# A change to a kernel

A Trainium2 kernel in raw Bass. Each change is traced through the code before it is run; then its result is given, and at the end why.

## The inputs

From the reference program:

~~~python
kernel_name = 'mk_lm_tower_d1_tok_ids1024_r4_67f6c7'
~~~

The reference program's inputs, by name, type and shape:

~~~text
x: int32 [64, 128]
L0_tok_domain_map: int32 [50257]
L0_tok_emb_table: float32 [50257, 256]
L0_tok_W_exp: float32 [8, 32, 256]
L0_tok_W_proj: float32 [8, 256, 32]
L0_attn_beta: float32 [16]
L0_attn_Wq: float32 [256, 256]
L0_attn_bq: float32 [256]
L0_attn_Wk: float32 [256, 256]
L0_attn_bk: float32 [256]
L0_attn_Wv: float32 [256, 256]
L0_attn_bv: float32 [256]
L0_attn_Wo: float32 [256, 256]
L0_attn_bo: float32 [256]
L0_ffn_Wg: float32 [256, 8]
L0_ffn_bg: float32 [8]
L0_ffn_We: float32 [256, 256]
L0_ffn_be: float32 [256]
~~~

## The kernel

This version passes the check below.

~~~python
import concourse.bass as bass
from concourse import mybir
from contextlib import ExitStack
FP32 = mybir.dt.float32
BF16 = mybir.dt.bfloat16
FP32R = mybir.dt.float32r
INT32 = mybir.dt.int32
ALU = mybir.AluOpType
ACT = mybir.ActivationFunctionType
AX = mybir.AxisListType
SEQ, BATCH = 64, 128
DIM = 256
VOCAB = 50257
N_DOM, EXPAND = 8, 32
HEADS, D_HEAD = 16, 16
DILATION = 4
N_EXP = 8
LN_EPS = 1e-5
TOKENS = SEQ * BATCH
TILE = 128
CHUNK = 2 * TILE
N_CHUNK = TOKENS // CHUNK
BLOCK = 32
BLOCKS = TILE // BLOCK
HALVES = DIM // 128
QUAD_HEADS = HEADS // 4
C_IDENT, C_MASK, C_SLOT, C_DOMAIN, C_END = 0, 128, 160, 164, 166
class Chunk:
    def __init__(self, offset, j=None):
        self.par = offset % 2
        self.quad = offset % 4
        self.k = offset if j is None else 4 * j + offset
        self.pair = offset // 2 if j is None else 2 * j + offset // 2
IDS_LAG, LAST_LAG = -2, 5
LOOP_FROM, LOOP_TO = 10, 30
def run_steps(engine, step):
    def peeled(n):
        step(lambda lag: Chunk(n - lag) if 0 <= n - lag < N_CHUNK else None)
    for n in range(LOOP_FROM):
        peeled(n)
    with engine.Fori(0, (LOOP_TO - LOOP_FROM) // 4) as j:
        for s in range(4):
            step(lambda lag: Chunk(LOOP_FROM + s - lag, j))
    for n in range(LOOP_TO, N_CHUNK + LAST_LAG):
        peeled(n)
def is_first(c):
    return isinstance(c.k, int) and c.k == 0
def wait_past(engine, sem, count):
    if not isinstance(count, int) or count > 0:
        engine.wait_ge(sem, count)
def at_most_all(count, per_chunk=1):
    return min(count, per_chunk * N_CHUNK) if isinstance(count, int) else count
def build_lm_tower(nc, ids, domain_map, emb_table, w_exp, w_proj, wq, wk, wv, wo, bo, wg, bg, we, be,
                   columns, consts, out):
    ctx = ExitStack()
    with ctx:
        def sb(name, shape, dt=FP32):
            return ctx.enter_context(nc.sbuf_tensor(name, shape, dt))
        def sem(name):
            return ctx.enter_context(nc.semaphore(name))
        const_sb = sb("const_sb", [128, C_END])
        ident = const_sb[:, C_IDENT:C_IDENT + 128]
        causal = const_sb[:, C_MASK:C_MASK + BLOCK]
        slot_mask = const_sb[:, C_SLOT:C_SLOT + 4]
        row_domain = const_sb[:, C_DOMAIN:C_DOMAIN + 2]
        ident_bf = sb("ident_bf", [128, 128], BF16)
        ones_bf = sb("ones_bf", [128, 128], BF16)
        w_exp_sb = sb("w_exp_sb", [128, HALVES, DIM])
        w_proj_sb = sb("w_proj_sb", [128, HALVES, DIM])
        wq_sb = sb("wq_sb", [128, HALVES, DIM])
        wk_sb = sb("wk_sb", [128, HALVES, DIM])
        wv_sb = sb("wv_sb", [128, HALVES, DIM])
        wo_sb = sb("wo_sb", [128, HALVES, DIM])
        wf_sb = sb("wf_sb", [128, HALVES, DIM + N_EXP])
        columns_sb = sb("columns_sb", [128, 4, HALVES])
        bq_sb, bk_sb, bv_sb, beta_sb = (columns_sb[:, n, :] for n in range(4))
        q_scale = sb("q_scale", [128, HALVES])
        q_bias = sb("q_bias", [128, HALVES])
        N_BIAS = 2 * DIM + N_EXP
        parts_of = {name: [sb(f"{name}_{part}", [128, HALVES, width], FP32R) for part in ("hi", "lo")]
                    for name, width in (("w_exp", DIM), ("w_proj", DIM), ("wq", DIM), ("wk", DIM), ("wv", DIM), ("wo", DIM), ("wf", DIM + N_EXP))}
        bias_row = sb("bias_row", [1, N_BIAS])
        bias_rest = sb("bias_rest", [1, N_BIAS])
        bias_rest2 = sb("bias_rest2", [1, N_BIAS])
        bo_sb = sb("bo_sb", [128, DIM])
        bias_parts = sb("bias_parts", [128, N_BIAS], BF16)
        minus_half = sb("minus_half", [128, 2])
        minus_one = sb("minus_one", [128, 2])
        eps = sb("eps", [128, 2])
        def pair(name, shape, dt=FP32):
            return [sb(f"{name}{p}", shape, dt) for p in range(2)]
        id_sb = pair("id_sb", [128, 2], INT32)
        dom_int = pair("dom_int", [128, 2], INT32)
        dom_bf = pair("dom_bf", [128, 2], BF16)
        def four(name, shape, dt=FP32):
            return [sb(f"{name}{p}", shape, dt) for p in range(4)]
        base = pair("base", [128, 2, DIM])
        base_hi = pair("base_hi", [128, HALVES, CHUNK], FP32R)
        base_lo = pair("base_lo", [128, HALVES, CHUNK], FP32R)
        dom_row = pair("dom_row", [128, CHUNK])
        expert_t = pair("expert_t", [128, HALVES, CHUNK])
        expert_hi = pair("expert_hi", [128, HALVES, CHUNK], FP32R)
        expert_lo = pair("expert_lo", [128, HALVES, CHUNK], FP32R)
        h1 = four("h1", [128, 2, DIM])
        h1_bo = four("h1_bo", [128, 2, DIM])
        xn1 = pair("xn1", [128, 2, DIM])
        xn1_hi = pair("xn1_hi", [128, HALVES, CHUNK], FP32R)
        xn1_lo = pair("xn1_lo", [128, HALVES, CHUNK], FP32R)
        q_t = pair("q_t", [128, HALVES, CHUNK])
        k_t = pair("k_t", [128, HALVES, CHUNK])
        k_slots = pair("k_slots", [128, HALVES, 4, CHUNK])
        v_diag = pair("v_diag", [128, 2, BLOCKS, 4, D_HEAD + 1, 4])
        scores = pair("scores", [128, 16, BLOCK])
        shifted = pair("shifted", [128, 16, BLOCK])
        probs = pair("probs", [128, 16, BLOCK])
        probs_t = [[sb(f"probs_t{p}{t}", [128, 16, BLOCK]) for t in range(2)] for p in range(2)]
        score_max = pair("score_max", [128, 16])
        prob_inv = pair("prob_inv", [128, 2, HEADS])
        context = pair("context", [128, 2, HEADS, D_HEAD])
        ctx_hi = pair("ctx_hi", [128, HALVES, CHUNK], FP32R)
        ctx_lo = pair("ctx_lo", [128, HALVES, CHUNK], FP32R)
        h2 = four("h2", [128, 2, DIM])
        xn2 = pair("xn2", [128, 2, DIM])
        xn2_hi = pair("xn2_hi", [128, HALVES, CHUNK], FP32R)
        xn2_lo = pair("xn2_lo", [128, HALVES, CHUNK], FP32R)
        out_sb = pair("out_sb", [128, 2, DIM])
        gate_max = pair("gate_max", [128, 2])
        gate_shift = pair("gate_shift", [128, 2, N_EXP])
        gate_exp = pair("gate_exp", [128, 2, N_EXP])
        gate_sum = pair("gate_sum", [128, 2])
        gate_best = pair("gate_best", [128, 2])
        ln = []
        for w in (1, 2):
            ln.append(dict(
                raw=pair(f"ln{w}_raw", [128, 2, 6]), stat=pair(f"ln{w}_stat", [128, 2, 2]),
                var=pair(f"ln{w}_var", [128, 2]), rstd=pair(f"ln{w}_rstd", [128, 2]),
                mr=pair(f"ln{w}_mr", [128, 2]), shift=pair(f"ln{w}_shift", [128, 2])))
        ps = ctx.enter_context(nc.psum_tensor("ps", [128, 8, 512], FP32))
        def halves(bank):
            return ps[:, bank, :].rearrange("p (a n) -> p a n", a=2)
        ps_ctx = ps[:, 0:2, 0:HEADS * (D_HEAD + 1)].rearrange("p t (m e) -> p t m e", m=HEADS)
        ps_bo = ps[:, 0, 0:DIM]
        ps_ctx_t, ps_xn2_t = halves(0), halves(1)
        ps_base_t, ps_attn = halves(2), halves(2)
        ps_k = halves(3)
        ps_scores = [ps[:, bank, :].rearrange("p (m t) -> p m t", t=BLOCK) for bank in (3, 2)]
        ps_ffn = ps[:, 4:6, 0:DIM + N_EXP]
        ps_dom, ps_expert = ps[:, 4, 0:CHUNK], halves(5)
        ps_v = halves(6)
        ps_wo_bv = ps[0:1, 6, 0:DIM]
        ps_q, ps_xn1_t, ps_tok = halves(7), halves(7), halves(7)
        s_consts, s_wexp, s_wproj, s_qkvw, s_wof, s_rows, s_columns = (
            sem(n) for n in ("consts_in", "wexp_in", "wproj_in", "qkv_weights_in", "wo_wffn_in", "bias_rows_in",
                             "columns_in"))
        s_passed = sem("passed")
        s_setup_v, s_setup_g, s_setup_a, s_setup_p = (sem(n) for n in ("setup_vector", "setup_pool", "setup_act",
                                                                       "setup_pe"))
        v_diag_cleared, weights_hi, weights_lo = (sem(n) for n in ("v_diag_cleared", "weights_hi", "weights_lo"))
        ids_in, base_in, dom_in, out_stored = ([sem(f"{n}{p}") for p in range(2)]
                                               for n in ("ids_in", "base_in", "dom_in", "out_stored"))
        dom_cast = sem("dom_cast")
        base_turned, dom_spread, expert_done, tok_done, xn1_turned = (
            sem(n) for n in ("base_turned", "dom_spread", "expert_done", "tok_done", "xn1_turned"))
        q_done, k_done, v_done, ctx_done, ctx_turned, attn_done, xn2_turned, ffn_done = (
            sem(n) for n in ("q_done", "k_done", "v_done", "ctx_done", "ctx_turned", "attn_done", "xn2_turned",
                             "ffn_done"))
        scores_done, scores_masked, max_done, scores_shifted, exp_done, probs_turned = (
                [sem(f"{n}{t}") for t in range(2)]
                for n in ("scores_done", "scores_masked", "max_done", "scores_shifted", "exp_done",
                          "probs_turned"))
        base_hi_saved, dom_saved, expert_hi_saved, xn1_saved, xn1_hi_saved, k_saved, q_saved, v_saved, ctx_hi_saved, xn2_saved, \
            xn2_hi_saved, gate_exp_done = (
                sem(n) for n in ("base_hi_saved", "dom_saved", "expert_hi_saved", "xn1_saved", "xn1_hi_saved", "k_saved", "q_saved",
                                 "v_saved", "ctx_hi_saved", "xn2_saved", "xn2_hi_saved", "gate_exp_done"))
        base_lo_saved, expert_masked, h1_saved, xn1_lo_saved, k_spread, inv_done, ctx_saved, ctx_lo_saved, h2_saved, xn2_lo_saved, gate_max_done, \
            gate_shifted, gate_sum_done, gate_ready, out_saved = (
                sem(n) for n in ("base_lo_saved", "expert_masked", "h1_saved", "xn1_lo_saved", "k_spread", "inv_done", "ctx_saved", "ctx_lo_saved",
                                 "h2_saved", "xn2_lo_saved", "gate_max_done", "gate_shifted", "gate_sum_done",
                                 "gate_ready", "out_saved"))
        ln_raw = [sem(f"ln{w}_raw_done") for w in (1, 2)]
        ln_stat = [sem(f"ln{w}_stat_done") for w in (1, 2)]
        expert_lo_saved, h1_bo_saved = sem("expert_lo_saved"), sem("h1_bo_saved")
        ln_var = [sem(f"ln{w}_var_done") for w in (1, 2)]
        ln_rstd = [sem(f"ln{w}_rstd_done") for w in (1, 2)]
        ln_mr = [sem(f"ln{w}_mr_done") for w in (1, 2)]
        ln_shift = [sem(f"ln{w}_shift_done") for w in (1, 2)]
        def stand_alone(engine, c):
            if not isinstance(c.k, int):
                engine.sem_inc(s_passed, 1)
        ids_by_chunk = ids.rearrange("(c p) t -> c p t", p=128)
        out_by_chunk = out.rearrange("(c t p) f -> c p t f", t=2, p=128)
        block = ctx.enter_context(nc.Block())
        @block.sync
        def _(sp):
            def load_ids(c):
                wait_past(sp, base_in[c.par], 32 * c.pair)
                wait_past(sp, dom_in[c.par], 32 * c.pair)
                stand_alone(sp, c)
                sp.dma_start(id_sb[c.par][:, :], ids_by_chunk[c.k]).then_inc(ids_in[c.par], 16)
            load_ids(Chunk(0))
            load_ids(Chunk(1))
            sp.dma_start(const_sb[:, :], consts).then_inc(s_consts, 16)
            sp.dma_start(columns_sb[:, :, :], columns).then_inc(s_columns, 16)
            sp.dma_start(w_exp_sb[:, :, :], w_exp.rearrange("(a p) m -> p a m", p=128)).then_inc(s_wexp, 16)
            sp.dma_start(w_proj_sb[:, :, :], w_proj.rearrange("(a p) m -> p a m", p=128)).then_inc(s_wproj, 16)
            sp.wait_ge(base_in[0], 32)
            for w, dst in ((wq, wq_sb), (wk, wk_sb), (wv, wv_sb)):
                sp.dma_start(dst[:, :, :], w.rearrange("(a p) m -> p a m", p=128)).then_inc(s_qkvw, 16)
            sp.dma_start(wo_sb[:, :, :], wo.rearrange("(a p) m -> p a m", p=128)).then_inc(s_wof, 16)
            sp.dma_start(wf_sb[:, :, 0:DIM], we.rearrange("(a p) m -> p a m", p=128)).then_inc(s_wof, 16)
            sp.dma_start(wf_sb[:, :, DIM:], wg.rearrange("(a p) m -> p a m", p=128)).then_inc(s_wof, 16)
            for b, at, n in ((bo, 0, DIM), (be, DIM, DIM), (bg, 2 * DIM, N_EXP)):
                sp.dma_start(bias_row[0:1, at:at + n], b.rearrange("(a n) -> a n", a=1)).then_inc(s_rows, 16)
            def step(chunk_of):
                if (c := chunk_of(IDS_LAG)) is not None:
                    load_ids(c)
                if (c := chunk_of(LAST_LAG)) is not None:
                    sp.wait_ge(out_saved, 2 * c.k + 2)
                    stand_alone(sp, c)
                    sp.dma_start(out_by_chunk[c.k], out_sb[c.par][:, :, :]).then_inc(out_stored[c.par], 16)
            run_steps(sp, step)
            for p in range(2):
                sp.wait_ge(out_stored[p], 16 * (N_CHUNK // 2))
        @block.gpsimd
        def _(pool):
            def gather(c):
                pool.wait_ge(ids_in[c.par], 16 * c.pair + 16)
                wait_past(pool, h1_saved, c.k - 1)
                wait_past(pool, dom_cast, c.k - 1)
                stand_alone(pool, c)
                for t in range(2):
                    pool.indirect_dma_start(base[c.par][:, t, :], None, emb_table,
                                            bass.IndirectOffsetOnAxis(id_sb[c.par][:, t:t + 1], 0))\
                        .then_inc(base_in[c.par], 16)
                for t in range(2):
                    pool.indirect_dma_start(dom_int[c.par][:, t:t + 1], None, domain_map,
                                            bass.IndirectOffsetOnAxis(id_sb[c.par][:, t:t + 1], 0))\
                        .then_inc(dom_in[c.par], 16)
            def cast_domains(c):
                pool.wait_ge(dom_in[c.par], 32 * c.pair + 32)
                wait_past(pool, dom_spread, c.k - 1)
                stand_alone(pool, c)
                pool.tensor_copy(dom_bf[c.par][:, :], dom_int[c.par][:, :]).then_inc(dom_cast, 1)
            def layernorm_scalars(w, c):
                L, p = ln[w], c.par
                pool.wait_ge(ln_stat[w], c.k + 1)
                wait_past(pool, xn1_saved if w == 0 else xn2_saved, c.k - 1)
                pool.tensor_tensor(L["var"][p][:, :], L["stat"][p][:, :, 1], eps[:, :], ALU.add)\
                    .then_inc(ln_var[w], 1)
                pool.wait_ge(ln_var[w], c.k + 1)
                pool.tensor_tensor(L["rstd"][p][:, :], L["var"][p][:, :], minus_half[:, :], ALU.pow)\
                    .then_inc(ln_rstd[w], 1)
                pool.wait_ge(ln_rstd[w], c.k + 1)
                pool.tensor_tensor(L["mr"][p][:, :], L["stat"][p][:, :, 0], L["rstd"][p][:, :], ALU.mult)\
                    .then_inc(ln_mr[w], 1)
                pool.wait_ge(ln_mr[w], c.k + 1)
                pool.tensor_tensor(L["shift"][p][:, :], L["mr"][p][:, :], minus_one[:, :], ALU.mult)\
                    .then_inc(ln_shift[w], 1)
            def save_expert_lo(c):
                pool.wait_ge(expert_hi_saved, c.k + 1)
                wait_past(pool, tok_done, c.k - 1)
                pool.tensor_tensor(expert_lo[c.par][:, :, :], expert_t[c.par][:, :, :],
                                   expert_hi[c.par][:, :, :].bitcast(FP32), ALU.subtract)\
                    .then_inc(expert_lo_saved, 1)
            def add_output_bias(c):
                pool.wait_ge(h1_saved, c.k + 1)
                if is_first(c):
                    pool.wait_ge(s_setup_a, 2)
                wait_past(pool, h2_saved, c.k - 3)
                pool.tensor_tensor(h1_bo[c.quad][:, :, :], h1[c.quad][:, :, :],
                                   bo_sb[:, :].unsqueeze(1).to_broadcast([128, 2, DIM]), ALU.add)\
                    .then_inc(h1_bo_saved, 1)
            def shift_scores(c, t):
                pool.wait_ge(max_done[t], c.k + 1)
                wait_past(pool, exp_done[t], c.k)
                pool.tensor_tensor(shifted[t][:, :, :], scores[t][:, :, :],
                                   score_max[t][:, :].unsqueeze(2).to_broadcast([128, 16, BLOCK]),
                                   ALU.subtract).then_inc(scores_shifted[t], 1)
            for tile, value in ((minus_half, -0.5), (minus_one, -1.0), (eps, LN_EPS)):
                pool.memset(tile[:, :], value).then_inc(s_setup_g, 1)
            pool.wait_ge(s_setup_g, 3)
            def step(chunk_of):
                if (c := chunk_of(4)) is not None:
                    shift_scores(c, 0)
                if (c := chunk_of(1)) is not None:
                    cast_domains(c)
                if (c := chunk_of(4)) is not None:
                    add_output_bias(c)
                    shift_scores(c, 1)
                if (c := chunk_of(2)) is not None:
                    layernorm_scalars(0, c)
                if (c := chunk_of(0)) is not None:
                    gather(c)
                if (c := chunk_of(1)) is not None:
                    save_expert_lo(c)
                if (c := chunk_of(5)) is not None:
                    layernorm_scalars(1, c)
            run_steps(pool, step)
        @block.scalar
        def _(act):
            act.wait_ge(s_columns, 16)
            act.activation(q_scale[:, :], beta_sb[:, :], ACT.Exp, scale=-1.0).then_inc(s_setup_a, 1)
            def round_weights(names, sbs, arrived, count):
                act.wait_ge(arrived, count)
                for name, w_sb in zip(names, sbs):
                    act.activation(parts_of[name][0][:, :, :], w_sb[:, :, :], ACT.Copy).then_inc(weights_hi, 1)
            round_weights(("w_exp",), (w_exp_sb,), s_wexp, 16)
            round_weights(("w_proj",), (w_proj_sb,), s_wproj, 16)
            def save_domains(c):
                act.wait_ge(dom_spread, c.k + 1)
                wait_past(act, expert_masked, c.k - 1)
                act.activation(dom_row[c.par][:, :], ps_dom, ACT.Copy).then_inc(dom_saved, 1)
            def normalise(w, c, src, dst, saved, turned):
                L, p = ln[w], c.par
                act.wait_ge(ln_shift[w], c.k + 1)
                wait_past(act, turned, c.k - 1)
                for t in range(2):
                    last = act.activation(dst[p][:, t, :], src[:, t, :], ACT.Identity,
                                          scale=L["rstd"][p][:, t:t + 1], bias=L["shift"][p][:, t:t + 1])
                last.then_inc(saved, 1)
            def save_hi(c, psum, hi, produced, saved, used):
                act.wait_ge(produced, c.k + 1)
                wait_past(act, used, c.k - 1)
                act.activation(hi[c.par][:, :, :], psum, ACT.Copy).then_inc(saved, 1)
            def save_expert_hi(c):
                act.wait_ge(expert_masked, c.k + 1)
                wait_past(act, tok_done, c.k - 1)
                act.activation(expert_hi[c.par][:, :, :], expert_t[c.par][:, :, :], ACT.Copy)\
                   .then_inc(expert_hi_saved, 1)
            def save_output_bias():
                act.wait_ge(s_setup_p, 2)
                act.activation(bo_sb[:, :], ps_bo, ACT.Copy).then_inc(s_setup_a, 1)
            def gate_exponentials(c):
                act.wait_ge(gate_shifted, c.k + 1)
                wait_past(act, gate_sum_done, c.k - 1)
                act.activation(gate_exp[c.par][:, :, :], gate_shift[c.par][:, :, :], ACT.Exp)\
                   .then_inc(gate_exp_done, 1)
            def save_k(c):
                act.wait_ge(k_done, c.k + 1)
                wait_past(act, k_spread, c.k - 1)
                for a in range(HALVES):
                    last = act.activation(k_t[c.par][:, a, :], ps_k[:, a, :], ACT.Identity,
                                          bias=bk_sb[:, a:a + 1])
                last.then_inc(k_saved, 1)
            def save_q(c):
                act.wait_ge(q_done, c.k + 1)
                if is_first(c):
                    act.wait_ge(s_setup_v, 3)
                for t in range(2):
                    wait_past(act, scores_done[t], c.k - 1)
                for a in range(HALVES):
                    last = act.activation(q_t[c.par][:, a, :], ps_q[:, a, :], ACT.Identity,
                                          scale=q_scale[:, a:a + 1], bias=q_bias[:, a:a + 1])
                last.then_inc(q_saved, 1)
            def save_v_diagonal(c):
                act.wait_ge(v_done, c.k + 1)
                wait_past(act, ctx_done, c.k - 1)
                if isinstance(c.k, int) and c.k < 2:
                    act.wait_ge(v_diag_cleared, 2 * c.k + 2)
                for b in range(BLOCKS):
                    for u in range(4):
                        last = act.activation(v_diag[c.par][32 * u:32 * u + 32, :, b, u, 0:D_HEAD, :],
                                              ps_v[32 * b:32 * b + 32, :, 64 * u:64 * u + 64]
                                              .rearrange("p t (d i) -> p t d i", i=4), ACT.Copy)
                last.then_inc(v_saved, 1)
            def exponentials(c, t):
                act.wait_ge(scores_shifted[t], c.k + 1)
                wait_past(act, probs_turned[t], c.k)
                act.activation(probs[t][:, :, :], shifted[t][:, :, :], ACT.Exp).then_inc(exp_done[t], 1)
            def step(chunk_of):
                if (c := chunk_of(5)) is not None:
                    normalise(1, c, h2[c.quad], xn2, xn2_saved, xn2_turned)
                if (c := chunk_of(2)) is not None:
                    save_k(c)
                if (c := chunk_of(0)) is not None:
                    save_hi(c, ps_base_t, base_hi, base_turned, base_hi_saved, expert_done)
                if (c := chunk_of(4)) is not None:
                    save_hi(c, ps_ctx_t, ctx_hi, ctx_turned, ctx_hi_saved, attn_done)
                if (c := chunk_of(0)) is not None:
                    save_domains(c)
                    if is_first(c):
                        round_weights(("wq", "wk", "wv"), (wq_sb, wk_sb, wv_sb), s_qkvw, 16 * 3)
                if (c := chunk_of(5)) is not None:
                    save_hi(c, ps_xn2_t, xn2_hi, xn2_turned, xn2_hi_saved, ffn_done)
                if (c := chunk_of(3)) is not None:
                    exponentials(c, 0)
                    exponentials(c, 1)
                if (c := chunk_of(2)) is not None:
                    save_q(c)
                if (c := chunk_of(1)) is not None:
                    normalise(0, c, h1[c.quad], xn1, xn1_saved, xn1_turned)
                if (c := chunk_of(0)) is not None:
                    save_expert_hi(c)
                if (c := chunk_of(1)) is not None:
                    save_hi(c, ps_xn1_t, xn1_hi, xn1_turned, xn1_hi_saved, v_done)
                if (c := chunk_of(2)) is not None:
                    save_v_diagonal(c)
                if (c := chunk_of(5)) is not None:
                    gate_exponentials(c)
                if (c := chunk_of(1)) is not None:
                    if is_first(c):
                        round_weights(("wo", "wf"), (wo_sb, wf_sb), s_wof, 16 * 3)
                if (c := chunk_of(2)) is not None:
                    if is_first(c):
                        save_output_bias()
            run_steps(act, step)
        @block.vector
        def _(dve):
            dve.wait_ge(s_consts, 16)
            dve.tensor_copy(ident_bf[:, :], ident)
            dve.memset(ones_bf[:, :], 1.0)
            dve.memset(bias_parts[:, :], 0.0).then_inc(s_setup_v, 1)
            dve.wait_ge(s_setup_a, 1)
            dve.tensor_scalar(q_scale[:, :], q_scale[:, :], float(D_HEAD) ** -0.5, None, ALU.mult)\
               .then_inc(s_setup_v, 1)
            dve.wait_ge(s_setup_v, 2)
            dve.tensor_tensor(q_bias[:, :], bq_sb[:, :], q_scale[:, :], ALU.mult).then_inc(s_setup_v, 1)
            def split_biases():
                dve.wait_ge(s_setup_p, 1)
                dve.wait_ge(s_rows, 16 * 3)
                dve.tensor_tensor(bias_row[0:1, 0:DIM], ps_wo_bv, bias_row[0:1, 0:DIM], ALU.add)\
                   .then_inc(s_setup_v, 1)
                dve.wait_ge(s_setup_v, 4)
                dve.tensor_copy(bias_parts[0:1, :], bias_row[0:1, :]).then_inc(s_setup_v, 1)
                dve.wait_ge(s_setup_v, 5)
                dve.tensor_tensor(bias_rest[0:1, :], bias_row[0:1, :], bias_parts[0:1, :], ALU.subtract)\
                   .then_inc(s_setup_v, 1)
                dve.wait_ge(s_setup_v, 6)
                dve.tensor_copy(bias_parts[32:33, :], bias_rest[0:1, :])
                dve.tensor_copy(bias_row[0:1, :].bitcast(BF16)[:, 0:N_BIAS], bias_rest[0:1, :])\
                   .then_inc(s_setup_v, 1)
                dve.wait_ge(s_setup_v, 7)
                dve.tensor_tensor(bias_rest2[0:1, :], bias_rest[0:1, :],
                                  bias_row[0:1, :].bitcast(BF16)[:, 0:N_BIAS], ALU.subtract)\
                   .then_inc(s_setup_v, 1)
                dve.wait_ge(s_setup_v, 8)
                dve.tensor_copy(bias_parts[64:65, :], bias_rest2[0:1, :]).then_inc(s_setup_v, 1)
            def split_weights(names, sbs, done_before):
                for n, (name, w_sb) in enumerate(zip(names, sbs)):
                    hi, lo = parts_of[name]
                    dve.wait_ge(weights_hi, done_before + n + 1)
                    dve.tensor_tensor(lo[:, :, :], w_sb[:, :, :], hi[:, :, :].bitcast(FP32), ALU.subtract)\
                       .then_inc(weights_lo, 1)
            def clear_v_diagonal(p):
                dve.memset(v_diag[p][:, :, :, :, :, :], 0.0).then_inc(v_diag_cleared, 1)
                dve.wait_ge(v_diag_cleared, 2 * p + 1)
                for u in range(4):
                    last = dve.memset(v_diag[p][32 * u:32 * u + 32, :, :, u, D_HEAD, :], 1.0)
                last.then_inc(v_diag_cleared, 1)
            clear_v_diagonal(0)
            split_weights(("w_exp",), (w_exp_sb,), 0)
            def save_lo(c, psum, hi, lo, hi_saved, saved, used):
                dve.wait_ge(hi_saved, c.k + 1)
                wait_past(dve, used, c.k - 1)
                dve.tensor_tensor(lo[c.par][:, :, :], psum, hi[c.par][:, :, :].bitcast(FP32), ALU.subtract)\
                   .then_inc(saved, 1)
            def statistics(w, c, src):
                L, p = ln[w], c.par
                dve.wait_ge(h1_saved if w == 0 else h2_saved, c.k + 1)
                wait_past(dve, ln_shift[w], c.k - 1)
                for t in range(2):
                    last = dve.bn_stats(L["raw"][p][:, t, :], src[:, t, :])
                last.then_inc(ln_raw[w], 1)
                dve.wait_ge(ln_raw[w], c.k + 1)
                stand_alone(dve, c)
                for t in range(2):
                    last = dve.bn_aggr(L["stat"][p][:, t, :], L["raw"][p][:, t, :])
                last.then_inc(ln_stat[w], 1)
            def mask_experts(c):
                dve.wait_ge(expert_done, c.k + 1)
                dve.wait_ge(dom_saved, c.k + 1)
                wait_past(dve, expert_lo_saved, c.k - 1)
                for a in range(HALVES):
                    last = dve.scalar_tensor_tensor(expert_t[c.par][:, a, :], dom_row[c.par][:, :],
                                                    row_domain[:, a:a + 1], ps_expert[:, a, :],
                                                    ALU.is_equal, ALU.mult)
                last.then_inc(expert_masked, 1)
            def first_residual(c):
                dve.wait_ge(tok_done, c.k + 1)
                dve.wait_ge(base_in[c.par], 32 * c.pair + 32)
                wait_past(dve, xn1_saved, c.k - 3)
                wait_past(dve, h1_bo_saved, c.k - 3)
                dve.scalar_tensor_tensor(h1[c.quad][:, :, :], ps_tok, 0.1, base[c.par][:, :, :],
                                         ALU.mult, ALU.add).then_inc(h1_saved, 1)
            def second_residual(c):
                dve.wait_ge(attn_done, c.k + 1)
                dve.wait_ge(h1_bo_saved, c.k + 1)
                wait_past(dve, xn2_saved, c.k - 3)
                wait_past(dve, out_saved, 2 * c.k - 6)
                dve.tensor_tensor(h2[c.quad][:, :, :], ps_attn, h1_bo[c.quad][:, :, :], ALU.add)\
                   .then_inc(h2_saved, 1)
            def spread_k(c):
                dve.wait_ge(k_saved, c.k + 1)
                for t in range(2):
                    wait_past(dve, scores_done[t], c.k - 1)
                for i in range(4):
                    last = dve.tensor_scalar(k_slots[c.par][:, :, i, :], k_t[c.par][:, :, :],
                                             slot_mask[:, i:i + 1], None, ALU.mult)
                last.then_inc(k_spread, 1)
            def mask_scores(c, t):
                dve.wait_ge(scores_done[t], c.k + 1)
                wait_past(dve, scores_shifted[t], c.k)
                dve.tensor_tensor(scores[t][:, :, :], ps_scores[t],
                                  causal.unsqueeze(1).to_broadcast([128, 16, BLOCK]), ALU.add)\
                   .then_inc(scores_masked[t], 1)
            def take_max(c, t):
                dve.wait_ge(scores_masked[t], c.k + 1)
                dve.tensor_reduce(score_max[t][:, :], scores[t][:, :, :], AX.X, ALU.max)\
                   .then_inc(max_done[t], 1)
            def turn_probs(c, t):
                dve.wait_ge(exp_done[t], c.k + 1)
                wait_past(dve, ctx_done, c.k - 1)
                dve.transpose(probs_t[c.par][t][:, :, :], probs[t][:, :, :]).then_inc(probs_turned[t], 1)
            def divide_context(c):
                dve.wait_ge(ctx_done, c.k + 1)
                wait_past(dve, ctx_turned, c.k - 1)
                dve.reciprocal(prob_inv[c.par][:, :, :], ps_ctx[:, :, :, D_HEAD]).then_inc(inv_done, 1)
                dve.wait_ge(inv_done, c.k + 1)
                dve.tensor_tensor(context[c.par][:, :, :, :], ps_ctx[:, :, :, 0:D_HEAD],
                                  prob_inv[c.par][:, :, :].unsqueeze(3).to_broadcast([128, 2, HEADS, D_HEAD]),
                                  ALU.mult).then_inc(ctx_saved, 1)
            def shift_gate(c):
                dve.wait_ge(ffn_done, c.k + 1)
                wait_past(dve, gate_exp_done, c.k - 1)
                dve.tensor_reduce(gate_max[c.par][:, :], ps_ffn[:, :, DIM:], AX.X, ALU.max)\
                   .then_inc(gate_max_done, 1)
                dve.wait_ge(gate_max_done, c.k + 1)
                dve.tensor_tensor(gate_shift[c.par][:, :, :], ps_ffn[:, :, DIM:],
                                  gate_max[c.par][:, :].unsqueeze(2).to_broadcast([128, 2, N_EXP]),
                                  ALU.subtract).then_inc(gate_shifted, 1)
            def best_probability(c):
                dve.wait_ge(gate_exp_done, c.k + 1)
                wait_past(dve, out_saved, 2 * c.k - 2)
                dve.tensor_reduce(gate_sum[c.par][:, :], gate_exp[c.par][:, :, :], AX.X, ALU.add)\
                   .then_inc(gate_sum_done, 1)
                dve.wait_ge(gate_sum_done, c.k + 1)
                dve.reciprocal(gate_best[c.par][:, :], gate_sum[c.par][:, :]).then_inc(gate_ready, 1)
            def final_residual(c):
                dve.wait_ge(gate_ready, c.k + 1)
                wait_past(dve, out_stored[c.par], 16 * c.pair)
                for t in range(2):
                    dve.scalar_tensor_tensor(out_sb[c.par][:, t, :], ps_ffn[:, t, 0:DIM],
                                             gate_best[c.par][:, t:t + 1], h2[c.quad][:, t, :],
                                             ALU.mult, ALU.add).then_inc(out_saved, 1)
            def step(chunk_of):
                if (c := chunk_of(0)) is not None:
                    save_lo(c, ps_base_t, base_hi, base_lo, base_hi_saved, base_lo_saved, expert_done)
                if (c := chunk_of(4)) is not None:
                    save_lo(c, ps_ctx_t, ctx_hi, ctx_lo, ctx_hi_saved, ctx_lo_saved, attn_done)
                if (c := chunk_of(2)) is not None:
                    spread_k(c)
                if (c := chunk_of(3)) is not None:
                    turn_probs(c, 0)
                if (c := chunk_of(5)) is not None:
                    save_lo(c, ps_xn2_t, xn2_hi, xn2_lo, xn2_hi_saved, xn2_lo_saved, ffn_done)
                if (c := chunk_of(3)) is not None:
                    turn_probs(c, 1)
                if (c := chunk_of(0)) is not None:
                    if is_first(c):
                        split_weights(("w_proj",), (w_proj_sb,), 1)
                    mask_experts(c)
                    if is_first(c):
                        split_weights(("wq", "wk", "wv"), (wq_sb, wk_sb, wv_sb), 2)
                if (c := chunk_of(4)) is not None:
                    second_residual(c)
                if (c := chunk_of(2)) is not None:
                    mask_scores(c, 0)
                if (c := chunk_of(1)) is not None:
                    save_lo(c, ps_xn1_t, xn1_hi, xn1_lo, xn1_hi_saved, xn1_lo_saved, v_done)
                if (c := chunk_of(4)) is not None:
                    statistics(1, c, h2[c.quad])
                if (c := chunk_of(5)) is not None:
                    shift_gate(c)
                if (c := chunk_of(2)) is not None:
                    take_max(c, 0)
                if (c := chunk_of(5)) is not None:
                    best_probability(c)
                if (c := chunk_of(3)) is not None:
                    divide_context(c)
                if (c := chunk_of(2)) is not None:
                    mask_scores(c, 1)
                    take_max(c, 1)
                if (c := chunk_of(5)) is not None:
                    final_residual(c)
                if (c := chunk_of(0)) is not None:
                    first_residual(c)
                    statistics(0, c, h1[c.quad])
                    if is_first(c):
                        clear_v_diagonal(1)
                if (c := chunk_of(1)) is not None:
                    if is_first(c):
                        split_weights(("wo", "wf"), (wo_sb, wf_sb), 5)
                        split_biases()
            run_steps(dve, step)
        @block.tensor
        def _(pe):
            def turn(src, dst, sem_done):
                for a in range(HALVES):
                    for t in range(2):
                        last = pe.transpose(dst[:, a, t * TILE:(t + 1) * TILE],
                                            src[:, t, a * 128:(a + 1) * 128], ident)
                last.then_inc(sem_done, 1)
            def features_out(dst, weight, src_hi, src_lo, sem_done):
                w_hi, w_lo = weight
                passes = ((w_hi, src_hi), (w_hi, src_lo), (w_lo, src_hi))
                for m in range(HALVES):
                    for a in range(HALVES):
                        for n, (w, src) in enumerate(passes):
                            last = pe.matmul(dst[:, m, :], w[:, a, m * 128:(m + 1) * 128], src[:, a, :],
                                             start=(a == 0 and n == 0), stop=(a == HALVES - 1 and n == 2))
                last.then_inc(sem_done, 1)
            def tokens_out(dst, weight, src_hi, src_lo, sem_done, bias=None):
                w_hi, w_lo = weight
                passes = ((src_hi, w_hi), (src_hi, w_lo), (src_lo, w_hi))
                for t in range(2):
                    for a in range(HALVES):
                        for n, (src, w) in enumerate(passes):
                            last = pe.matmul(dst[:, t, :], src[:, a, t * TILE:(t + 1) * TILE], w[:, a, :],
                                             start=(a == 0 and n == 0),
                                             stop=(a == HALVES - 1 and n == 2 and bias is None))
                    if bias is not None:
                        last = pe.matmul(dst[:, t, :], ones_bf[:, :], bias, start=False, stop=True)
                last.then_inc(sem_done, 1)
            def turn_base(c):
                if is_first(c):
                    pe.wait_ge(s_consts, 16)
                pe.wait_ge(base_in[c.par], 32 * c.pair + 32)
                wait_past(pe, base_lo_saved, c.k)
                wait_past(pe, scores_masked[1], c.k - 2)
                wait_past(pe, h2_saved, c.k - 4)
                turn(base[c.par], ps_base_t, base_turned)
            def spread_domains(c):
                if is_first(c):
                    pe.wait_ge(s_setup_v, 1)
                pe.wait_ge(dom_cast, c.k + 1)
                wait_past(pe, dom_saved, c.k)
                wait_past(pe, out_saved, 2 * c.k - 10)
                for t in range(2):
                    last = pe.matmul(ps_dom[:, t * TILE:(t + 1) * TILE],
                                     dom_bf[c.par][:, t:t + 1].to_broadcast([128, 128]), ident_bf[:, :],
                                     start=True, stop=True)
                last.then_inc(dom_spread, 1)
            def expert_product(c):
                if is_first(c):
                    pe.wait_ge(weights_lo, 1)
                pe.wait_ge(base_lo_saved, c.k + 1)
                wait_past(pe, expert_masked, c.k)
                wait_past(pe, out_saved, 2 * c.k - 10)
                features_out(ps_expert, parts_of["w_exp"], base_hi[c.par], base_lo[c.par], expert_done)
            def token_projection(c):
                if is_first(c):
                    pe.wait_ge(weights_lo, 2)
                pe.wait_ge(expert_lo_saved, c.k + 1)
                wait_past(pe, h1_saved, c.k)
                wait_past(pe, q_saved, c.k - 1)
                wait_past(pe, xn1_lo_saved, c.k)
                tokens_out(ps_tok, parts_of["w_proj"], expert_hi[c.par], expert_lo[c.par], tok_done)
            def turn_xn1(c):
                pe.wait_ge(xn1_saved, c.k + 1)
                wait_past(pe, xn1_lo_saved, c.k)
                wait_past(pe, q_saved, c.k)
                pe.wait_ge(h1_saved, c.k + 1)
                turn(xn1[c.par], ps_xn1_t, xn1_turned)
            def k_product(c):
                if is_first(c):
                    pe.wait_ge(weights_lo, 5)
                pe.wait_ge(xn1_lo_saved, c.k + 1)
                wait_past(pe, k_saved, c.k)
                wait_past(pe, scores_masked[0], c.k)
                features_out(ps_k, parts_of["wk"], xn1_hi[c.par], xn1_lo[c.par], k_done)
            def q_product(c):
                pe.wait_ge(xn1_lo_saved, c.k + 1)
                wait_past(pe, q_saved, c.k)
                pe.wait_ge(h1_saved, at_most_all(c.k + 2))
                features_out(ps_q, parts_of["wq"], xn1_hi[c.par], xn1_lo[c.par], q_done)
            def v_product(c):
                if is_first(c):
                    pe.wait_ge(s_setup_v, 4)
                pe.wait_ge(xn1_lo_saved, c.k + 1)
                wait_past(pe, v_saved, c.k)
                tokens_out(ps_v, parts_of["wv"], xn1_hi[c.par], xn1_lo[c.par], v_done)
            def score_product(c, t):
                pe.wait_ge(q_saved, c.k + 1)
                pe.wait_ge(k_spread, c.k + 1)
                wait_past(pe, scores_masked[t], c.k)
                if t == 0:
                    pe.wait_ge(k_saved, c.k + 1)
                else:
                    pe.wait_ge(base_lo_saved, at_most_all(c.k + 3))
                    wait_past(pe, h2_saved, c.k - 1)
                stand_alone(pe, c)
                for b in range(BLOCKS):
                    cols = slice(t * TILE + b * BLOCK, t * TILE + (b + 1) * BLOCK)
                    for u in range(4):
                        rows = slice(64 * (u % 2), 64 * (u % 2) + 64)
                        last = pe.matmul(ps_scores[t][32 * u:32 * u + 32, 4 * b:4 * b + 4, :],
                                         q_t[c.par][rows, u // 2, cols],
                                         k_slots[c.par][rows, u // 2, :, cols], start=True, stop=True)
                last.then_inc(scores_done[t], 1)
            def context_product(c):
                if is_first(c):
                    pe.wait_ge(s_setup_a, 2)
                pe.wait_ge(v_saved, c.k + 1)
                for t in range(2):
                    pe.wait_ge(probs_turned[t], c.k + 1)
                wait_past(pe, ctx_saved, c.k)
                wait_past(pe, ctx_lo_saved, c.k)
                wait_past(pe, xn2_lo_saved, c.k - 1)
                for t in range(2):
                    for i in range(4):
                        for b in range(BLOCKS):
                            last = pe.matmul(ps_ctx[32 * b:32 * b + 32, t, 4 * i:4 * i + 4, :],
                                             probs_t[c.par][t][:, 4 * b + i, :],
                                             v_diag[c.par][:, t, b, :, :, i], start=True, stop=True)
                last.then_inc(ctx_done, 1)
            def turn_context(c):
                pe.wait_ge(ctx_saved, c.k + 1)
                wait_past(pe, ctx_lo_saved, c.k)
                turn(context[c.par][:, :, :, :].rearrange("p t m d -> p t (m d)"), ps_ctx_t, ctx_turned)
            def output_product(c):
                if is_first(c):
                    pe.wait_ge(weights_lo, 6)
                pe.wait_ge(ctx_lo_saved, c.k + 1)
                wait_past(pe, h2_saved, c.k)
                pe.wait_ge(scores_masked[1], at_most_all(c.k + 2))
                pe.wait_ge(base_lo_saved, at_most_all(c.k + 5))
                tokens_out(ps_attn, parts_of["wo"], ctx_hi[c.par], ctx_lo[c.par], attn_done)
            def turn_xn2(c):
                pe.wait_ge(xn2_saved, c.k + 1)
                wait_past(pe, xn2_lo_saved, c.k)
                pe.wait_ge(ctx_saved, at_most_all(c.k + 2))
                turn(xn2[c.par], ps_xn2_t, xn2_turned)
            def feed_forward(c):
                if is_first(c):
                    pe.wait_ge(weights_lo, 7)
                pe.wait_ge(xn2_lo_saved, c.k + 1)
                wait_past(pe, out_saved, 2 * c.k)
                pe.wait_ge(dom_saved, at_most_all(c.k + 6))
                pe.wait_ge(expert_masked, at_most_all(c.k + 6))
                tokens_out(ps_ffn, parts_of["wf"], xn2_hi[c.par], xn2_lo[c.par], ffn_done,
                           bias_parts[:, DIM:])
            def add_up_v_bias():
                pe.wait_ge(s_columns, 16)
                pe.wait_ge(s_wof, 16 * 3)
                for a in range(HALVES):
                    last = pe.matmul(ps_wo_bv, bv_sb[:, a:a + 1], wo_sb[:, a, :],
                                     start=(a == 0), stop=(a == HALVES - 1))
                last.then_inc(s_setup_p, 1)
            def spread_output_bias():
                pe.wait_ge(s_setup_v, 9)
                pe.matmul(ps_bo, ones_bf[:, :], bias_parts[:, 0:DIM], start=True, stop=True)\
                  .then_inc(s_setup_p, 1)
            def step(chunk_of):
                if (c := chunk_of(2)) is not None:
                    k_product(c)
                if (c := chunk_of(1)) is not None:
                    token_projection(c)
                if (c := chunk_of(4)) is not None:
                    turn_context(c)
                if (c := chunk_of(5)) is not None:
                    turn_xn2(c)
                if (c := chunk_of(0)) is not None:
                    turn_base(c)
                if (c := chunk_of(2)) is not None:
                    v_product(c)
                if (c := chunk_of(0)) is not None:
                    spread_domains(c)
                if (c := chunk_of(2)) is not None:
                    q_product(c)
                if (c := chunk_of(4)) is not None:
                    output_product(c)
                if (c := chunk_of(0)) is not None:
                    expert_product(c)
                if (c := chunk_of(2)) is not None:
                    score_product(c, 0)
                if (c := chunk_of(1)) is not None:
                    turn_xn1(c)
                if (c := chunk_of(5)) is not None:
                    feed_forward(c)
                if (c := chunk_of(3)) is not None:
                    context_product(c)
                if (c := chunk_of(2)) is not None:
                    score_product(c, 1)
                if (c := chunk_of(1)) is not None:
                    if is_first(c):
                        add_up_v_bias()
                if (c := chunk_of(2)) is not None:
                    if is_first(c):
                        spread_output_bias()
            run_steps(pe, step)
def lay_out_constants():
    import numpy as np
    c = np.zeros((128, C_END), np.float32)
    p = np.arange(128)
    c[:, C_IDENT:C_IDENT + 128] = np.eye(128)
    query, key = (p % BLOCK)[:, None], np.arange(BLOCK)[None, :]
    seen = (query // 16 == key // 16) & (key <= query)
    c[:, C_MASK:C_MASK + BLOCK] = np.where(seen, 0.0, -1e30)
    c[:, C_SLOT:C_SLOT + 4] = (p // D_HEAD % 4)[:, None] == np.arange(4)[None, :]
    c[:, C_DOMAIN:C_DOMAIN + 2] = (p[:, None] + 128 * np.arange(2)[None, :]) // EXPAND
    return c
def kernel(**inputs):
    import numpy as np
    import concourse.bacc as bacc
    from concourse.bass_utils import run_bass_kernel_spmd
    a = {k: np.asarray(v) for k, v in inputs.items()}
    order = a["x"].reshape(SEQ // DILATION, DILATION, BATCH).transpose(2, 1, 0).reshape(N_CHUNK, 2, 128)
    in_ctx_order = a["L0_attn_Wo"].T.reshape(4, 4, D_HEAD, DIM).transpose(1, 0, 2, 3).reshape(DIM, DIM)
    bv_in_ctx_order = a["L0_attn_bv"].reshape(4, 4, D_HEAD).transpose(1, 0, 2).reshape(DIM)
    wv_in_quad_order = a["L0_attn_Wv"].T.reshape(DIM, 4, 4, D_HEAD).transpose(0, 1, 3, 2).reshape(DIM, DIM)
    per_feature = [a["L0_attn_bq"], a["L0_attn_bk"], bv_in_ctx_order, np.repeat(a["L0_attn_beta"], D_HEAD)]
    arrays = {
        "ids": order.transpose(0, 2, 1).reshape(N_CHUNK * 128, 2),
        "domain_map": a["L0_tok_domain_map"].reshape(VOCAB, 1),
        "emb_table": a["L0_tok_emb_table"],
        "w_exp": a["L0_tok_W_exp"].reshape(DIM, DIM).T,
        "w_proj": a["L0_tok_W_proj"].transpose(0, 2, 1).reshape(DIM, DIM),
        "wq": a["L0_attn_Wq"].T, "wk": a["L0_attn_Wk"].T, "wv": wv_in_quad_order, "wo": in_ctx_order,
        "columns": np.stack([x.reshape(HALVES, 128).T for x in per_feature], 1),
        "bo": a["L0_attn_bo"],
        "wg": a["L0_ffn_Wg"], "bg": a["L0_ffn_bg"], "we": a["L0_ffn_We"], "be": a["L0_ffn_be"],
        "consts": lay_out_constants(),
    }
    arrays = {k: np.ascontiguousarray(v) for k, v in arrays.items()}
    nc = bacc.Bacc("TRN2", target_bir_lowering=False, num_devices=1)
    args = {k: nc.dram_tensor(k, v.shape, mybir.dt.from_np(v.dtype), kind="ExternalInput").ap()
            for k, v in arrays.items()}
    out = nc.dram_tensor("out", (TOKENS, DIM), FP32, kind="ExternalOutput").ap()
    build_lm_tower(nc, out=out, **args)
    r = run_bass_kernel_spmd(nc, [arrays], core_ids=[0])
    got = np.asarray(r.results[0]["out"])
    return got.reshape(BATCH, DILATION, SEQ // DILATION, DIM).transpose(2, 1, 0, 3).reshape(SEQ, BATCH, DIM)
~~~

## The check

Each version is built for the chip and then run in the instruction-level simulator with its race detector on. The run must end, and the outputs must be finite and agree with the reference within bounds. A version can fail by a data race, a semaphore race, a deadlock, NaN or inf, wrong values, a read of memory that it has not written, or a refusal by the build. The simulator fills memory that was never written with NaN and refuses most reads of bytes that still belong to an earlier tile.

## Change 1, to the kernel above

~~~diff
--- before.py
+++ after.py
@@ -139,7 +139,7 @@
         def halves(bank):
             return ps[:, bank, :].rearrange("p (a n) -> p a n", a=2)
         ps_ctx = ps[:, 0:2, 0:HEADS * (D_HEAD + 1)].rearrange("p t (m e) -> p t m e", m=HEADS)
-        ps_bo = ps[:, 0, 0:DIM]
+        ps_bo, ps_wo_bv = ps[:, 0, 0:DIM], ps[0:1, 1, 0:DIM]
         ps_ctx_t, ps_xn2_t = halves(0), halves(1)
         ps_base_t, ps_attn = halves(2), halves(2)
         ps_k = halves(3)
@@ -147,7 +147,6 @@
         ps_ffn = ps[:, 4:6, 0:DIM + N_EXP]
         ps_dom, ps_expert = ps[:, 4, 0:CHUNK], halves(5)
         ps_v = halves(6)
-        ps_wo_bv = ps[0:1, 6, 0:DIM]
         ps_q, ps_xn1_t, ps_tok = halves(7), halves(7), halves(7)
         s_consts, s_wexp, s_wproj, s_qkvw, s_wof, s_rows, s_columns = (
             sem(n) for n in ("consts_in", "wexp_in", "wproj_in", "qkv_weights_in", "wo_wffn_in", "bias_rows_in",
@@ -387,6 +386,9 @@
                     exponentials(c, 1)
                 if (c := chunk_of(2)) is not None:
                     save_q(c)
+                if (c := chunk_of(3)) is not None:
+                    if is_first(c):
+                        save_output_bias()
                 if (c := chunk_of(1)) is not None:
                     normalise(0, c, h1[c.quad], xn1, xn1_saved, xn1_turned)
                 if (c := chunk_of(0)) is not None:
@@ -400,9 +402,6 @@
                 if (c := chunk_of(1)) is not None:
                     if is_first(c):
                         round_weights(("wo", "wf"), (wo_sb, wf_sb), s_wof, 16 * 3)
-                if (c := chunk_of(2)) is not None:
-                    if is_first(c):
-                        save_output_bias()
             run_steps(act, step)
         @block.vector
         def _(dve):
@@ -585,9 +584,10 @@
                 if (c := chunk_of(0)) is not None:
                     first_residual(c)
                     statistics(0, c, h1[c.quad])
+                if (c := chunk_of(1)) is not None:
                     if is_first(c):
                         clear_v_diagonal(1)
-                if (c := chunk_of(1)) is not None:
+                if (c := chunk_of(2)) is not None:
                     if is_first(c):
                         split_weights(("wo", "wf"), (wo_sb, wf_sb), 5)
                         split_biases()
@@ -674,8 +674,6 @@
                 pe.wait_ge(h1_saved, at_most_all(c.k + 2))
                 features_out(ps_q, parts_of["wq"], xn1_hi[c.par], xn1_lo[c.par], q_done)
             def v_product(c):
-                if is_first(c):
-                    pe.wait_ge(s_setup_v, 4)
                 pe.wait_ge(xn1_lo_saved, c.k + 1)
                 wait_past(pe, v_saved, c.k)
                 tokens_out(ps_v, parts_of["wv"], xn1_hi[c.par], xn1_lo[c.par], v_done)
@@ -773,6 +771,9 @@
                     expert_product(c)
                 if (c := chunk_of(2)) is not None:
                     score_product(c, 0)
+                if (c := chunk_of(3)) is not None:
+                    if is_first(c):
+                        spread_output_bias()
                 if (c := chunk_of(1)) is not None:
                     turn_xn1(c)
                 if (c := chunk_of(5)) is not None:
@@ -784,9 +785,6 @@
                 if (c := chunk_of(1)) is not None:
                     if is_first(c):
                         add_up_v_bias()
-                if (c := chunk_of(2)) is not None:
-                    if is_first(c):
-                        spread_output_bias()
             run_steps(pe, step)
 def lay_out_constants():
     import numpy as np
~~~

### Trace

1. The diff, hunk by hunk.
 - `ps_wo_bv` moves from bank 6 to bank 1, partition 0, 256 columns; `ps_bo` stays in bank 0.
 - The old `ps_wo_bv` line on bank 6 goes.
 - ACT: `save_output_bias()` is added under `chunk_of(3)`, after `save_q`.
 - ACT: its call at the end of `chunk_of(2)` is removed.
 - DVE: `clear_v_diagonal(1)` goes from step 0 to step 1; `split_weights` of wo, wf and `split_biases()` go from step 1 to step 2.
 - PE: `v_product` loses its first-chunk wait `s_setup_v` 4.
 - PE: `spread_output_bias()` is added under `chunk_of(3)`, after `score_product(c, 0)`.
 - PE: its call at the end of step 2 is removed.

2. Does bank 1 have another user while `ps_wo_bv` is live? `add_up_v_bias` writes it at the end of PE step 1. The other users are `ps_ctx` with t=1 (`context_product`, first at step 3) and `ps_xn2_t` (step 5). In step 3 `spread_output_bias` stands before `context_product` and has `pe.wait_ge(s_setup_v, 9)`, the last increment of `split_biases`, whose first instruction is the read of `ps_wo_bv`. The read is therefore over before bank 1 is rewritten.

3. The removed wait in `v_product` kept `ps_v` off bank 6 until the bias row had been read. With `ps_wo_bv` gone from bank 6, its only user is `ps_v`, guarded by `v_saved`. No hazard remains there.

4. Bank 0: `spread_output_bias` writes it in step 3, and ACT reads it after `s_setup_p` 2. `context_product` of chunk 0 waits `s_setup_a` 2, so that read precedes its write. The order is kept.

5. `v_diag[1]`: the memsets now run at the end of DVE step 1. The first writer after them is `save_v_diagonal` of chunk 1, ACT step 3, which waits `v_diag_cleared` 4 (2·1+2). The clears make 1, 2, then 3, 4, and `wait_ge(v_diag_cleared, 2 * p + 1)` is 3 for p=1. This matches.

6. Can `split_biases` at the end of DVE step 2 be reached? Before it comes `first_residual` of chunk 2, needing `tok_done` 3, from `token_projection` at the front of PE step 3, ahead of `spread_output_bias`. `weights_hi` 6 and 7 come from the end of ACT step 1; `s_setup_p` 1 from PE step 1. In PE step 3, `k_product(1)` needs `xn1_lo_saved` 2 and `scores_masked[0]` 1, both in DVE step 2 before `first_residual`. No cycle appears through DVE.

7. Who waits for `s_setup_a` 2? The count is 1 from the `q_scale` exponential and 2 from `save_output_bias`, now in ACT step 3. Its waiters are `context_product` of chunk 0 and, on Pool, `add_output_bias` of chunk 0: `if is_first(c): pool.wait_ge(s_setup_a, 2)`. The latter runs in Pool step 4 (`chunk_of(4)`), in the order `shift_scores(0, 0)`, `cast_domains(3)`, `add_output_bias(0)`, `shift_scores(0, 1)`.

8. What stands on ACT before the moved call? In step 3, `exponentials(c, 0)` and `exponentials(c, 1)` for chunk 0, then `save_q(1)`, then `save_output_bias()`. `exponentials(0, 1)` has `act.wait_ge(scores_shifted[1], 1)`. The only increment of `scores_shifted[1]` is in `shift_scores(c, 1)`; its first is chunk 0's in Pool step 4, behind `add_output_bias(0)`.

9. Followed round with values: ACT stops at `scores_shifted[1] >= 1` while it reads 0. Pool runs `shift_scores(0, 0)` (`max_done[0]` 1 comes from DVE step 2), so `exponentials(0, 0)` can go. Pool then stops at `s_setup_a >= 2` while it reads 1, once any earlier wait has cleared. The second increment lies behind the blocked ACT wait. Each engine's stream executes its waits in program order; the Trainium skill's PSUM page states that the ScalarE and GpSimdE queues are strict FIFO. Neither can pass.

10. Does any other line raise either semaphore? `s_setup_a` is incremented at just two places, and `scores_shifted[1]` only in `shift_scores`. Before the change, `save_output_bias` ended ACT step 2, ahead of `exponentials(0, 1)`, and so the loop was open.

11. Steps 2 to 5 leave no race from the relocated bank or the moved memsets. The cycle of step 9 depends on no timing and is reached in the peeled steps, before any output is stored. The forecast is that ACT and Pool wait on each other for ever, a deadlock.

Verdict before the run: it deadlocks (chance of passing: 2 in 100).

### Result

The version deadlocked.

~~~text
DeadlockException: Deadlock detected!
simulate(): machine quiescent with 12 timeline(s) still parked — deadlock:
  Core 0: ACT waits for PL, PL waits for ACT.
  The program has branches, so an instruction said to be still to come may never run.
  Core 0: ACT is stuck at I-1142 (Activation, kernel.py:368): scores_shifted1 (Sem144) is 0 and must be >= 1. PL I-336 (TensorTensor, kernel.py:275) would add 1, but comes 1 instruction after I-334, where PL is stuck; 15 more instructions would add to it.
  Core 0: PL is stuck at I-334 (TensorTensor, kernel.py:269): setup_act (Sem110) is 1 and must be >= 2. ACT I-1147 (Activation, kernel.py:331) would add 1, but comes 3 instructions after I-1142, where ACT is stuck.
  Core 0: DVE is stuck at I-2200 (StreamTranspose, kernel.py:512): exp_done1 (Sem146) is 0 and must be >= 1. ACT I-1142 (Activation, kernel.py:368) w
~~~

## Trying a fix

Steps 8 and 9 found this: ACT I-1142 lacks `scores_shifted1`, due from PL I-336; PL I-334 lacks `setup_act` 2, due from ACT I-1147. Pool can issue `shift_scores(c, 1)` before `add_output_bias(c)`; moving ACT's call alone earlier meets `score_product(1, 0)` needing `save_q(1)`.

~~~diff
--- before.py
+++ after.py
@@ -285,6 +285,6 @@
                     cast_domains(c)
                 if (c := chunk_of(4)) is not None:
+                    shift_scores(c, 1)
                     add_output_bias(c)
-                    shift_scores(c, 1)
                 if (c := chunk_of(2)) is not None:
                     layernorm_scalars(0, c)
~~~

`shift_scores(0, 1)` needs only `max_done[1]` 1 from DVE step 2, so ACT passes both exponentials, `save_q(1)` lets PE reach `spread_output_bias`, and `s_setup_a` becomes 2 before ACT waits for Pool's layernorm of chunk 2. The swap applies to every chunk, but both functions keep their own waits and `h1_bo` is first needed in DVE step 4. The remaining risk is a hidden race from the moved setup work; it looks small. Chance of passing: 93 in 100.

The patched version passed the check.

The pass confirms that the Pool order closed the loop and that no second fault of the checked kinds lay behind it; the patched version was not run on a chip. The patch cures the fault and keeps every hunk of the change. It gives up `add_output_bias(c)` ahead of the wait for `max_done[1]`, and for all chunks. Exchanging the two calls for chunk 0 alone would open the same loop (not run).

## Why change 1 failed

The deciding rule comes from the code and the message: an increment placed after a wait in one stream cannot help satisfy that wait. Before the change, `save_output_bias` ended ACT step 2, ahead of chunk 0's exponentials, so Pool's bias addition never held up a wait in front of that call. The Trainium skill's page on hangs lists an unsatisfiable set of semaphore waits as a cause, so a chip would hang too (not run).

The trace in hindsight. The forecast was right. Steps 7 to 9 decided it, and step 10 correctly gives what protected the passing kernel. The trace left out the PE arm: `score_product(1, 0)` needs `q_saved` 2 from `save_q(1)`, so `spread_output_bias` behind it was out of reach too. That arm follows from the blocked ACT wait and needed no mend of its own once Pool's order was changed. Step 8's list for ACT step 3 also leaves out `save_k(1)`, `save_hi` of the base and `save_domains(3)`, which stand before the exponentials; the last needs `cast_domains(3)` from Pool step 4, which comes ahead of `add_output_bias(0)` and so does not join the cycle. The patched version keeps the bank 1 placement, the moved memsets and the dropped `v_product` wait, which agrees with steps 2 to 5 for the simulator only.

To carry over. When a one-time setup call moves later in an engine's stream, list every wait now ahead of it and check that no other engine must have passed a wait on that setup before it can satisfy one of them. Do this on each engine of the setup chain, here PE as well as ACT.
